# A change to a kernel

A Trainium2 kernel in raw Bass. Each change is traced through the code before it is run; then its result is given, and at the end why.

## The inputs

From the reference program:

~~~python
kernel_name = 'mk_xattn_ffn_d1_seqx_r8_1d647a'
~~~

The reference program's inputs, by name, type and shape:

~~~text
x: float32 [2, 512, 128]
ctx_1024: float32 [2, 77, 128]
L0_xattn_q_w: float32 [128, 128]
L0_xattn_q_b: float32 [128]
L0_xattn_k_w: float32 [128, 128]
L0_xattn_k_b: float32 [128]
L0_xattn_v_w: float32 [128, 128]
L0_xattn_v_b: float32 [128]
L0_xattn_o_w: float32 [128, 128]
L0_xattn_o_b: float32 [128]
L0_ffn_gate_w: float32 [8, 128]
L0_ffn_w_gate: float32 [8, 128, 176]
L0_ffn_w_up: float32 [8, 128, 176]
L0_ffn_w_down: float32 [8, 176, 128]
L0_ffn_sw_gate: float32 [128, 352]
L0_ffn_sw_up: float32 [128, 352]
L0_ffn_sw_down: float32 [352, 128]
~~~

## The kernel

This version passes the check below. Parts that the changes do not touch are left out, as marked.

~~~python
from contextlib import ExitStack
import numpy as np
import concourse.bass as bass
from concourse import mybir
F32 = mybir.dt.float32
F32R = mybir.dt.float32r
BF16 = mybir.dt.bfloat16
ALU = mybir.AluOpType
ACT = mybir.ActivationFunctionType
AX = mybir.AxisListType
P = 128
D = 128
NB = 2
S = 512
S_CTX = 77
WINDOW = 64
H = 16
DH = D // H
E = 8
F = 176
FS = 2 * F
HID = E * F + FS
NCH = -(-HID // P)
NEXP = E * F // P
NSH = NCH - NEXP
NARROW = FS - (NSH - 1) * P
assert NEXP * P == E * F
CW = 3 * P
GT = 4 * P
HALVES = [slice(0, GT // 2), slice(GT // 2, GT)]
LAST = 2 * NCH - 1
POOL_LOW = [NCH - 1, LAST - 1]
LN_EPS = 1e-5
TOP_SCALE = 2.5
TOP_EPS = 1e-20
MASKED = -1e30
TILES = [
    [(0, 0, 128)],
    [(1, 0, 128)],
    [(0, 128, 32), (1, 128, 32), (0, 160, 64)],
    [(0, 224, 128)],
    [(0, 352, 128)],
    [(0, 480, 32), (1, 160, 96)],
    [(1, 256, 128)],
    [(1, 384, 128)],
]
NT = len(TILES)
GROUPS = [[3, 4, 5, 6], [7, 0, 1, 2]]
ATT_ROWS = [128, 128, 64]
NQ = sum(ATT_ROWS)
QCOL = [0, 128, 256]
KEY2 = 128 - WINDOW
NK2 = S_CTX - KEY2
H2 = H // 2
R2 = H2 * NK2
STEPS = [(0, g) for g in range(4)] + [(1, g) for g in range(4)] + [(2, 0)]
def columns(**widths):
    at, found = 0, {}
    for name, w in widths.items():
        found[name] = (at, at + w)
        at += w
    return found, at
C1, C1_W = columns(ident=P, half=8, thr=E * E)
C2, C2_W = columns(cosk=NB * S_CTX, sink=NB * S_CTX, m16=H, m8=H2, valid=1, cosq=NQ, sinq=NQ)
AW, AW_W = columns(ctxT=NB * S_CTX, kw=D, kws=D, vw=D, ctx2T=NB * R2, bias=4, gw=E, qw=D, qws=D, ow=D)
CB_W = P + S_CTX + NK2
def build(nc, x, attw, c1, c2, cbf, sel, rows, wall, out):
    with ExitStack() as ctx:
        def sb(name, shape, dt=F32):
            return ctx.enter_context(nc.sbuf_tensor(name, shape, dt))
        def sem(name):
            return ctx.enter_context(nc.semaphore(name))
# ... lines 73 to 99 left out
        smax2 = sb("smax2", [64, H])
        prob = sb("prob", [P, 8, 4, S_CTX])
        prob2 = sb("prob2", [64, H, NK2])
        probT = sb("probT", [R2, 2, 4 * P])
        rden = sb("rden", [P, 3, H])
        cn = sb("cn", [P, 3, D])
        cT = sb("cT", [P, 3, P])
        lg = sb("lg", [P, 2, 4, E])
        lmax = sb("lmax", [P, 2, 4])
        lexp = sb("lexp", [P, 2, 4, E])
        lsum = sb("lsum", [P, 2, 4])
        lrec = sb("lrec", [P, 2, 4])
        lp = sb("lp", [P, 2, 4, E])
        ldif = sb("ldif", [P, 2, 4, E, E])
        lrank = sb("lrank", [P, 2, 4, E])
        lsel = sb("lsel", [P, 2, 4, E])
        tsum = sb("tsum", [P, 2, 4])
        trec = sb("trec", [P, 2, 4])
        comb = sb("comb", [P, 2, 4, E])
        comb2 = sb("comb2", [P, 2, 4, 2 * E])
        combT = sb("combT", [2 * E, 2, GT], F32R)
        spread = sb("spread", [P, NEXP, GT])
        xT_hi = sb("xT_hi", [P, 2, GT], F32R)
        xT_lo = sb("xT_lo", [P, 2, GT], F32R)
        xrT = sb("xrT", [P, 2, GT])
        sg = sb("sg", [P, 3, GT])
        sc = sb("sc", [P, 3, GT])
        hid = sb("hid", [P, 3, GT])
        hid_hi = sb("hid_hi", [P, 4, GT], F32R)
        hid_lo = sb("hid_lo", [P, 4, GT], F32R)
        last_hid_hi, last_hid_lo = xT_hi[:, 0, :], xT_lo[:, 0, :]
        bank = [ctx.enter_context(nc.psum_tensor(f"bank{i}", [P, 512], F32)) for i in range(8)]
        gate_ps, up_ps, down_ps = bank[0], bank[1:3], bank[3]
        spread_ps = (bank[4], bank[7])
        att = bank[5:8]
        scores_ps = att[0:2]
        pT_ps = [att[2], att[0]]
        ctx_ps = [att[1], bank[4], att[1]]
        TC, PC = 256, 384
        ld_xf, ld_xa, ld_x7 = sem("ld_xf"), sem("ld_xa"), sem("ld_x7")
        ld_attw, ld_c1, ld_c2, ld_cb = sem("ld_attw"), sem("ld_c1"), sem("ld_c2"), sem("ld_cb")
        ld_ob, ld_vb, ld_sel = sem("ld_ob"), sem("ld_vb"), sem("ld_sel")
        W_LOADS = [(0, 1), (1, 3), (3, 6), (6, 10), (10, NCH)]
        ld_w = [sem(f"ld_w{i}") for i in range(len(W_LOADS))]
        stored = sem("stored")
        dve_raw, pool_raw = sem("dve_raw"), sem("pool_raw")
        pool_added = sem("pool_added")
        var_ready, rstd_ready = sem("var_ready"), sem("rstd_ready")
        pool_gw, sel_ready, w_hi_ready = sem("pool_gw"), sem("sel_ready"), sem("w_hi_ready")
        w0_lo_ready, w_lo_ready = sem("w0_lo_ready"), sem("w_lo_ready")
        xn1_ready, xn1T_ps, xn1T_ready = sem("xn1_ready"), sem("xn1T_ps"), sem("xn1T_ready")
        k_ps, v_ps, q_ps = sem("k_ps"), sem("v_ps"), sem("q_ps")
        kT_ready, q_ready = sem("kT_ready"), sem("q_ready")
        kbd_ready = sem("kbd_ready")
        v_ready, v2_ready = sem("v_ready"), sem("v2_ready")
        scores_done, scores_read, prob_ready = sem("scores_done"), sem("scores_read"), sem("prob_ready")
        pT_done, pT_read, ctx_done = sem("pT_done"), sem("pT_read"), sem("ctx_done")
        cn_ready, cT_ps, cT_ready = sem("cn_ready"), sem("cT_ps"), sem("cT_ready")
        o_ps, x1_ready = sem("o_ps"), sem("x1_ready")
        xn_ready = sem("xn_ready")
        xT_ps, xT_hi_ready, xT_lo_ready = sem("xT_ps"), sem("xT_hi_ready"), sem("xT_lo_ready")
        xrT_ps, xrT_ready = sem("xrT_ps"), sem("xrT_ready")
        logit_ps, logit_read, lexp_ready, comb_ready = sem("logit_ps"), sem("logit_read"), sem("lexp_ready"), sem("comb_ready")
        combT_ps, combT_ready, spread_done, spread_ready = (sem(n) for n in ("combT_ps", "combT_ready", "spread_done", "spread_ready"))
        gate_done, silu_done, scaled, up_done = sem("gate_done"), sem("silu_done"), sem("scaled"), sem("up_done")
        hid_done, hi_done, lo_done, down_done = sem("hid_done"), sem("hi_done"), sem("lo_done"), sem("down_done")
        pool_lo = sem("pool_lo")
        last_hid, last_hi, last_lo = sem("last_hid"), sem("last_hi"), sem("last_lo")
        y_ready = sem("y_ready")
        aw = {n: attw_sb[:, a:b] for n, (a, b) in AW.items()}
        cc = {n: c1_sb[:, a:b] for n, (a, b) in C1.items()} | {n: c2_sb[:, a:b] for n, (a, b) in C2.items()}
        ident = cc["ident"]
        identb, mask01, mask2 = cb[:, 0:P], cb[:, P:P + S_CTX], cb[:, P + S_CTX:CB_W]
        nk = NB * S_CTX
        def gate_bank(m):
            return att[0] if m > NCH and (m - NCH) % 2 else gate_ps
        def width(c):
            return NARROW if c == NSH - 1 else P
        def wait_low(engine, m):
            if m in POOL_LOW:
                engine.wait_ge(pool_lo, POOL_LOW.index(m) + 1)
            else:
                engine.wait_ge(lo_done, m + 1 - sum(n < m for n in POOL_LOW))
        def scaled_before(m):
            g, c = divmod(m, NCH)
            return g * NEXP + max(c - NSH, 0)
        def batches(t):
            return [(t, 0, P)] if t < 2 else [(0, 0, 32), (1, 32, 64)]
        block = ctx.enter_context(nc.Block())
        @block.sync
        def _(sp):
            sp.dma_start(xr[:, 3:7, :], x[:, 3:7, :]).then_inc(ld_xf, 16)
            sp.dma_start(c1_sb[:], c1).then_inc(ld_c1, 16)
            sp.dma_start(w[:, 0:1, :], wall[:, 0:1, :]).then_inc(ld_w[0], 16)
            sp.dma_start(c2_sb[:], c2).then_inc(ld_c2, 16)
            for i, (a, b) in list(enumerate(W_LOADS))[1:]:
                sp.dma_start(w[:, a:b, :], wall[:, a:b, :]).then_inc(ld_w[i], 16)
                if i == 1:
                    sp.dma_start(vb[:], rows[1:2, :].partition_broadcast(P)).then_inc(ld_vb, 16)
                if i == 2:
                    sp.dma_start(sel_sb[:], sel).then_inc(ld_sel, 16)
                    sp.dma_start(cb[:], cbf).then_inc(ld_cb, 16)
                if i == 3:
                    sp.dma_start(xr[:, 7:8, :], x[:, 7:8, :]).then_inc(ld_x7, 16)
            for g in range(2):
                for half in range(2):
                    sp.wait_ge(y_ready, 2 * g + half + 1)
                    cols = slice(256 * half, 256 * half + 256)
                    sp.dma_start(out[:, g, cols], xrT[:, g, cols]).then_inc(stored, 16)
            sp.wait_ge(stored, 16 * 4)
        @block.gpsimd
        def _(pool):
            n_raw, n_var = [0], [0]
            def then(ins):
                n_raw[0] += 1
                ins.then_inc(pool_raw, 1)
                pool.wait_ge(pool_raw, n_raw[0])
            def make_rstd(a, b):
                n_var[0] += 1
                pool.wait_ge(var_ready, n_var[0])
                then(nc.gpsimd.tensor_scalar(rstd[:, a:b], mv[:, a:b, 1], LN_EPS, None, ALU.add))
                nc.gpsimd.tensor_tensor(rstd[:, a:b], rstd[:, a:b], cc["half"][:, 0:b - a], ALU.pow).then_inc(rstd_ready, 1)
            def weights_low(c):
                pool.wait_ge(w_hi_ready, c + 1)
                nc.gpsimd.tensor_tensor(w_lo[:, c, :], w[:, c, :], w_hi[:, c, :].bitcast(F32), ALU.subtract).then_inc(w_lo_ready, 1)
            def block_keys(b):
                pool.wait_ge(kT_ready, 1)
                nc.gpsimd.tensor_tensor(kbd[:, b], kT[:, None, b * S_CTX:(b + 1) * S_CTX].to_broadcast([P, H, S_CTX]),
                                        cc["m16"][:, :, None].to_broadcast([P, H, S_CTX]), ALU.mult).then_inc(kbd_ready, 1)
            def block_last_values():
                pool.wait_ge(v_ready, 1)
                m8 = cc["m8"][0:R2, None, :]
                bd = vbd2[:].rearrange("r b j h d -> r (b j) h d")
                nc.gpsimd.tensor_copy(bd[:, :, :, DH], m8.to_broadcast([R2, 2 * NB, H2]))
                nc.gpsimd.tensor_tensor(bd[:, :, :, 0:DH], v2[:].rearrange("r b (j h d) -> r (b j) h d", j=2, h=H2),
                                        m8[:, :, :, None].to_broadcast([R2, 2 * NB, H2, DH]), ALU.mult).then_inc(v2_ready, 1)
            def hidden_low(m):
                pool.wait_ge(hi_done, m + 1)
                pool.wait_ge(down_done, m - 3)
                nc.gpsimd.tensor_tensor(hid_lo[:, m % 4, :], hid[:, m % 3, :], hid_hi[:, m % 4, :].bitcast(F32),
                                        ALU.subtract).then_inc(pool_lo, 1)
            pool.wait_ge(ld_xf, 16)
            pool.wait_ge(ld_ob, 16)
            nc.gpsimd.tensor_tensor(xr[:, 5:7, :], xr[:, 5:7, :], ob[:, None, :].to_broadcast([P, 2, D]), ALU.add).then_inc(pool_added, 1)
            pool.wait_ge(ld_c1, 16)
            make_rstd(3, 7)
            make_rstd(NT, NT + 3)
            pool.wait_ge(ld_attw, 16)
            then(nc.gpsimd.tensor_copy(gw_hl[:, 0:E], aw["gw"]))
            nc.gpsimd.tensor_tensor(gw_hl[:, E:2 * E], aw["gw"], gw_hl[:, 0:E].bitcast(F32), ALU.subtract).then_inc(pool_gw, 1)
            weights_low(1)
            weights_low(2)
            block_keys(0)
            for m in range(2 * NCH):
                c = m % NCH
                if c >= NSH:
                    pool.wait_ge(silu_done, m + 1)
                    pool.wait_ge(spread_ready, scaled_before(m) + 1)
                    if m >= 3:
                        pool.wait_ge(hid_done, m - 2)
                    nc.gpsimd.tensor_tensor(sc[:, m % 3, :], sg[:, m % 3, :], spread[:, c - NSH, :],
                                            ALU.mult).then_inc(scaled, 1)
                for c in SPLIT_AT.get(m, []):
                    weights_low(c)
                if m - 1 in POOL_LOW:
                    hidden_low(m - 1)
                if m == 0:
                    block_keys(1)
                if m == 3:
                    block_last_values()
                if m == 7:
                    make_rstd(7, 8)
                for t in range(3):
                    if m == steps_at("project", t) // 2:
                        make_rstd(t, t + 1)
        @block.scalar
        def _(act):
            act.dma_start(ob[:], rows[0:1, :].partition_broadcast(P)).then_inc(ld_ob, 16)
            act.dma_start(xr[:, 0:3, :], x[:, 0:3, :]).then_inc(ld_xa, 16)
            act.dma_start(attw_sb[:], attw).then_inc(ld_attw, 16)
            def weights_high(c):
                if c in [a for a, _ in W_LOADS]:
                    act.wait_ge(ld_w[[a for a, _ in W_LOADS].index(c)], 16)
                nc.scalar.copy(w_hi[:, c, :], w[:, c, :]).then_inc(w_hi_ready, 1)
            def xT_high(g):
                act.wait_ge(xT_ps, g + 1)
                nc.scalar.copy(xT_hi[:, g, :], att[0][:, :]).then_inc(xT_hi_ready, 1)
            def xrT_copy(g):
                act.wait_ge(xrT_ps, g + 1)
                nc.scalar.copy(xrT[:, g, :], att[2][:, :]).then_inc(xrT_ready, 1)
            def route_exp(g):
                act.wait_ge(logit_read, g + 1)
                nc.scalar.activation(lexp[:, g], lexp[:, g], ACT.Exp).then_inc(lexp_ready, 1)
            def combT_copy(g):
                act.wait_ge(combT_ps, g + 1)
                nc.scalar.copy(combT[:, g, :], spread_ps[0][0:2 * E, :]).then_inc(combT_ready, 1)
            def spread_copy(n):
                act.wait_ge(spread_done, n + 1)
                if n >= NEXP:
                    act.wait_ge(scaled, n - NEXP + 1)
                nc.scalar.copy(spread[:, n % NEXP, :], spread_ps[n % NEXP % 2][:, :]).then_inc(spread_ready, 1)
            def attend_exp(steps):
                for s in steps:
                    p = prob[:, s] if s < 8 else prob2[:]
                    act.wait_ge(scores_read, s + 1)
                    nc.scalar.activation(p, p, ACT.Exp).then_inc(prob_ready, 1)
            def select(n):
                part = slice(SEL_PARTS[n], SEL_PARTS[n + 1])
                act.wait_ge(ld_sel, 16)
                nc.scalar.copy(sel_r[:, part, :], sel_sb[:, part, :]).then_inc(sel_ready, 1)
            def silu(m):
                wc = width(m % NCH)
                act.wait_ge(gate_done, m + 1)
                if m >= 3:
                    act.wait_ge(hid_done, m - 2)
                nc.scalar.activation(sg[0:wc, m % 3, :], gate_bank(m)[0:wc, :], ACT.Silu).then_inc(silu_done, 1)
            def hidden_high(m):
                wc = width(m % NCH)
                act.wait_ge(hid_done, m + 1)
                if m >= 4:
                    act.wait_ge(down_done, m - 3)
                nc.scalar.copy(hid_hi[0:wc, m % 4, :], hid[0:wc, m % 3, :]).then_inc(hi_done, 1)
            def ctxT_copy(t):
                r = ATT_ROWS[t]
                act.wait_ge(cT_ps, t + 1)
                nc.scalar.copy(cT[:, t, 0:r], ctx_ps[t][:, TC:TC + r]).then_inc(cT_ready, 1)
            weights_high(0)
            xT_high(0)
            weights_high(1)
            weights_high(2)
            act.wait_ge(xn1T_ps, 1)
            nc.scalar.copy(xn1T[:], down_ps[:, 0:NQ]).then_inc(xn1T_ready, 1)
            route_exp(0)
            for m in range(2 * NCH):
                if m == EXP_UNIT:
                    attend_exp(range(3, 9))
                if m == NCH:
                    route_exp(1)
                    hidden_high(m - 1)
                silu(m)
                for i in (2 * m, 2 * m + 1):
                    if i == 2 * EXP_UNIT - 1:
                        attend_exp(range(3))
                    spread_at(i, spread_copy)
                    for step, n in ATTENTION.get(i, []):
                        if step == "turn_ctx":
                            ctxT_copy(n)
                if m == NCH - 1:
                    xT_high(1)
                if m in SEL_UNITS:
                    select(SEL_UNITS.index(m))
                for c in SPLIT_AT.get(m, []):
                    weights_high(c)
                if 2 * m + 2 in COMB_AT:
                    combT_copy(m // NCH)
                if m not in (0, NCH):
                    hidden_high(m - 1)
                if m % NCH == 0:
                    xrT_copy(m // NCH)
            for h, cols in enumerate(HALVES):
                act.wait_ge(last_hid, h + 1)
                nc.scalar.copy(last_hid_hi[:, cols], hid[:, LAST % 3, cols]).then_inc(last_hi, 1)
        @block.vector
        def _(dve):
            n_raw, n_rstd = [0], [0]
            def mark(ins):
                n_raw[0] += 1
                ins.then_inc(dve_raw, 1)
                return n_raw[0]
            def then(ins):
                dve.wait_ge(dve_raw, mark(ins))
            def norm_stats(tiles, at):
                for i, t in enumerate(tiles):
                    last = nc.vector.bn_stats(stats[:, at + i, :], xr[:, t, :])
                then(last)
                for i in range(len(tiles)):
                    last = nc.vector.bn_aggr(mv[:, at + i, :], stats[:, at + i, :])
                last.then_inc(var_ready, 1)
            def normalise(tiles, at):
                n_rstd[0] += 1
                dve.wait_ge(rstd_ready, n_rstd[0])
                for i, t in enumerate(tiles):
                    last = nc.vector.tensor_scalar(xn[:, at + i, :], xr[:, t, :], mv[:, at + i, 0:1],
                                                   rstd[:, at + i:at + i + 1], ALU.subtract, ALU.mult)
                    if at < NT:
                        last.then_inc(xn_ready, 1)
                return last
            def add_ob(a, b):
                return nc.vector.tensor_tensor(xr[:, a:b, :], xr[:, a:b, :],
                                               ob[:, None, :].to_broadcast([P, b - a, D]), ALU.add)
            def xT_low(g):
                dve.wait_ge(xT_hi_ready, g + 1)
                nc.vector.tensor_tensor(xT_lo[:, g, :], att[0][:, :], xT_hi[:, g, :].bitcast(F32),
                                        ALU.subtract).then_inc(xT_lo_ready, 1)
            def logit_bank(g):
                return (up_ps[1], att[1])[g][:, 0:8 * E]
            def route_sub(g):
                dve.wait_ge(logit_ps, g + 1)
                then(nc.vector.tensor_reduce(lg[:, g], logit_bank(g).rearrange("p (t s e) -> p t e s", t=4, s=2), AX.X, ALU.add))
                then(nc.vector.tensor_reduce(lmax[:, g, :], lg[:, g], AX.X, ALU.max))
                nc.vector.tensor_tensor(lexp[:, g], lg[:, g], lmax[:, g, :, None].to_broadcast([P, 4, E]),
                                        ALU.subtract).then_inc(logit_read, 1)
            def route(g):
                dve.wait_ge(lexp_ready, g + 1)
                flat = ldif[:, g].rearrange("p t e j -> p t (e j)")
                summed = mark(nc.vector.tensor_reduce(lsum[:, g, :], lexp[:, g], AX.X, ALU.add))
                differ = mark(nc.vector.tensor_tensor(ldif[:, g], lexp[:, g, :, None, :].to_broadcast([P, 4, E, E]),
                                                      lexp[:, g, :, :, None].to_broadcast([P, 4, E, E]), ALU.subtract))
                dve.wait_ge(dve_raw, summed)
                inverse = mark(nc.vector.reciprocal(lrec[:, g, :], lsum[:, g, :]))
                dve.wait_ge(dve_raw, differ)
                before = mark(nc.vector.tensor_tensor(flat, flat, cc["thr"][:, None, :].to_broadcast([P, 4, E * E]), ALU.is_ge))
                dve.wait_ge(dve_raw, inverse)
                nc.vector.tensor_tensor(lp[:, g], lexp[:, g], lrec[:, g, :, None].to_broadcast([P, 4, E]), ALU.mult)
                dve.wait_ge(dve_raw, before)
                then(nc.vector.tensor_reduce(lrank[:, g], ldif[:, g], AX.X, ALU.add))
                then(nc.vector.scalar_tensor_tensor(out=lsel[:, g], in0=lrank[:, g], scalar=1.5, in1=lp[:, g],
                                                    op0=ALU.is_lt, op1=ALU.mult))
                then(nc.vector.tensor_reduce(tsum[:, g, :], lsel[:, g], AX.X, ALU.add))
                then(nc.vector.tensor_scalar(tsum[:, g, :], tsum[:, g, :], TOP_EPS, None, ALU.add))
                then(nc.vector.reciprocal(trec[:, g, :], tsum[:, g, :]))
                then(nc.vector.scalar_tensor_tensor(out=comb[:, g], in0=lsel[:, g], scalar=TOP_SCALE,
                                                    in1=trec[:, g, :, None].to_broadcast([P, 4, E]),
                                                    op0=ALU.mult, op1=ALU.mult))
                then(nc.vector.tensor_copy(comb2[:, g, :, 0:E].bitcast(F32R), comb[:, g]))
                nc.vector.tensor_tensor(comb2[:, g, :, E:2 * E], comb[:, g], comb2[:, g, :, 0:E],
                                        ALU.subtract).then_inc(comb_ready, 1)
            def rope(dst, b, in1, in2, bias1, bias2, cos, sin):
                nc.vector.scalar_tensor_tensor(out=dst, in0=in1, scalar=bias1, in1=cos, op0=ALU.add, op1=ALU.mult)
                then(nc.vector.scalar_tensor_tensor(out=b, in0=in2, scalar=bias2, in1=sin, op0=ALU.add, op1=ALU.mult))
                return nc.vector.tensor_tensor(dst, dst, b, ALU.add)
            def keys():
                dve.wait_ge(k_ps, 1)
                dve.wait_ge(ld_c2, 16)
                rope(kT[:], k2[:], att[1][:, 0:nk], att[1][:, nk:2 * nk],
                     aw["bias"][:, 2:3], aw["bias"][:, 3:4], cc["cosk"], cc["sink"]).then_inc(kT_ready, 1)
            def queries():
                dve.wait_ge(q_ps, 1)
                rope(qT[:], q2[:], down_ps[:, 0:NQ], att[0][:, 0:NQ],
                     aw["bias"][:, 0:1], aw["bias"][:, 1:2], cc["cosq"], cc["sinq"]).then_inc(q_ready, 1)
            def values():
                dve.wait_ge(v_ps, 1)
                dve.wait_ge(ld_vb, 16)
                nc.vector.tensor_tensor(v2[:], spread_ps[0][0:R2, NB * D:2 * NB * D].rearrange("k (b d) -> k b d", b=NB),
                                        vb[0:R2, None, :].to_broadcast([R2, NB, D]), ALU.add)
                for b in range(NB):
                    last = nc.vector.tensor_tensor(
                        vaug[:, b, :, 0:DH],
                        spread_ps[0][0:S_CTX, b * D:(b + 1) * D].rearrange("k (h d) -> k h d", h=H),
                        vb[0:S_CTX, :].rearrange("k (h d) -> k h d", h=H), ALU.add)
                last.then_inc(v_ready, 1)
            def softmax_max(s):
                dve.wait_ge(scores_done, s + 1)
                if s < 8:
                    sc_ = scores_ps[s % 2][:, 0:4 * S_CTX].rearrange("q (h k) -> q h k", h=4)
                    top, dst, shape = smax[:, s, :], prob[:, s], [P, 4, S_CTX]
                else:
                    sc_ = scores_ps[s % 2][0:64, 0:H * NK2].rearrange("q (h k) -> q h k", h=H)
                    top, dst, shape = smax2[:], prob2[:], [64, H, NK2]
                then(nc.vector.tensor_reduce(top, sc_, AX.X, ALU.max))
                nc.vector.tensor_tensor(dst, sc_, top[:, :, None].to_broadcast(shape), ALU.subtract).then_inc(scores_read, 1)
            def probT_copy(p):
                dve.wait_ge(pT_done, p + 1)
                if p >= 2:
                    dve.wait_ge(ctx_done, p - 1)
                r, n = (S_CTX, 4 * P) if p < 8 else (R2, 2 * 64)
                nc.vector.tensor_copy(probT[0:r, p % 2, 0:n], pT_ps[p % 2][0:r, 0:n]).then_inc(pT_read, 1)
            def ctx_norm(t):
                r = ATT_ROWS[t]
                dve.wait_ge(ctx_done, (4, 8, 9)[t])
                cv = ctx_ps[t][0:r, 0:H * (DH + 1)].rearrange("q (h d) -> q h d", h=H)
                then(nc.vector.reciprocal(rden[0:r, t, :], cv[:, :, DH]))
                nc.vector.tensor_tensor(cn[0:r, t, :].rearrange("q (h d) -> q h d", h=H), cv[:, :, 0:DH],
                                        rden[0:r, t, :, None].to_broadcast([r, H, DH]), ALU.mult).then_inc(cn_ready, 1)
            def add_attention(t):
                r = ATT_ROWS[t]
                dve.wait_ge(o_ps, t + 1)
                scalar = 1.0 if t < 2 else cc["valid"][0:r, :]
                ins = nc.vector.scalar_tensor_tensor(out=xr[0:r, t, :], in0=ctx_ps[t][0:r, PC:PC + D], scalar=scalar,
                                                     in1=xr[0:r, t, :], op0=ALU.mult, op1=ALU.add)
                ins.then_inc(x1_ready, 1)
                dve.wait_ge(x1_ready, t + 1)
                norm_stats([t], t)
            def hidden(m):
                g, c = divmod(m, NCH)
                wc = width(c)
                if c >= NSH:
                    dve.wait_ge(scaled, scaled_before(m) + 1)
                else:
                    dve.wait_ge(silu_done, m + 1)
                dve.wait_ge(up_done, m + 1)
                if m >= 3:
                    dve.wait_ge(hi_done, m - 2)
                    wait_low(dve, m - 3)
                s = (sc if c >= NSH else sg)[0:wc, m % 3, :]
                nc.vector.tensor_tensor(hid[0:wc, m % 3, :], s, up_ps[m % 2][0:wc, :], ALU.mult).then_inc(hid_done, 1)
            def hidden_low(m):
                wc = width(m % NCH)
                dve.wait_ge(hi_done, m + 1)
                if m >= 4:
                    dve.wait_ge(down_done, m - 3)
                nc.vector.tensor_tensor(hid_lo[0:wc, m % 4, :], hid[0:wc, m % 3, :],
                                        hid_hi[0:wc, m % 4, :].bitcast(F32), ALU.subtract).then_inc(lo_done, 1)
            def hidden_last():
                m, s = LAST, LAST % 3
                dve.wait_ge(scaled, 2 * NEXP)
                dve.wait_ge(up_done, m + 1)
                dve.wait_ge(hi_done, m - 2)
                wait_low(dve, m - 3)
                for cols in HALVES:
                    nc.vector.tensor_tensor(hid[:, s, cols], sc[:, s, cols], up_ps[m % 2][:, cols], ALU.mult).then_inc(last_hid, 1)
                for h, cols in enumerate(HALVES):
                    dve.wait_ge(last_hi, h + 1)
                    nc.vector.tensor_tensor(last_hid_lo[:, cols], hid[:, s, cols], last_hid_hi[:, cols].bitcast(F32),
                                            ALU.subtract).then_inc(last_lo, 1)
            def finish(g):
                dve.wait_ge(down_done, NCH * (g + 1))
                dve.wait_ge(xrT_ready, g + 1)
                for half in range(2):
                    cols = slice(256 * half, 256 * half + 256)
                    nc.vector.tensor_tensor(xrT[:, g, cols], down_ps[:, cols], xrT[:, g, cols], ALU.add).then_inc(y_ready, 1)
            nc.vector.memset(vaug[:], 1.0)
            dve.wait_ge(ld_xf, 16)
            dve.wait_ge(ld_ob, 16)
            added = mark(add_ob(3, 5))
            dve.wait_ge(dve_raw, added)
            for t in range(3, 7):
                if t == 5:
                    dve.wait_ge(pool_added, 1)
                last = nc.vector.bn_stats(stats[:, t, :], xr[:, t, :])
            then(last)
            for t in range(3, 7):
                last = nc.vector.bn_aggr(mv[:, t, :], stats[:, t, :])
            last.then_inc(var_ready, 1)
            dve.wait_ge(ld_xa, 16)
            norm_stats([0, 1, 2], NT)
            normalise([3, 4, 5, 6], 3)
            dve.wait_ge(w_hi_ready, 1)
            nc.vector.tensor_tensor(w_lo[:, 0, :], w[:, 0, :], w_hi[:, 0, :].bitcast(F32),
                                    ALU.subtract).then_inc(w0_lo_ready, 1)
            normalise([0, 1, 2], NT).then_inc(xn1_ready, 1)
            xT_low(0)
            keys()
            route_sub(0)
            dve.wait_ge(xn1_ready, 1)
            add_ob(0, 3)
            values()
            route(0)
            for m in range(2 * NCH):
                g, c = divmod(m, NCH)
                if m == NCH:
                    route(1)
                if m == NCH + 2:
                    finish(0)
                for i in (2 * m, 2 * m + 1):
                    for step, n in ATTENTION.get(i - 2, []):
                        if step == "project":
                            normalise([n], n)
                    for step, n in ATTENTION.get(i, []):
                        if step == "scores":
                            softmax_max(n)
                        if step == "turn_probs":
                            probT_copy(n)
                        if step == "context" and n in (3, 7, 8):
                            ctx_norm(min(n // 4, 2))
                        if step == "project":
                            add_attention(n)
                if m == 9:
                    normalise([7], 7)
                if m == LAST:
                    hidden_last()
                    break
                if m == LAST - 1:
                    hidden_low(m - 1)
                hidden(m)
                if m == NCH - 2:
                    xT_low(1)
                if m == NCH - 1:
                    route_sub(1)
                if m not in (0, NCH, LAST - 1):
                    hidden_low(m - 1)
                if m == 0:
                    queries()
                if m == 7:
                    dve.wait_ge(ld_x7, 16)
                    then(add_ob(7, 8))
                    norm_stats([7], 7)
            finish(1)
        @block.tensor
        def _(pe):
            def turn_x(g):
                for i, t in enumerate(GROUPS[g]):
                    pe.wait_ge(xn_ready, 4 * g + i + 1)
                    last = nc.tensor.transpose(att[0][:, i * P:(i + 1) * P], xn[:, t, :], ident)
                last.then_inc(xT_ps, 1)
            def turn_xr(g):
                for i, t in enumerate(GROUPS[g]):
                    last = nc.tensor.transpose(att[2][:, i * P:(i + 1) * P], xr[:, t, :], ident)
                last.then_inc(xrT_ps, 1)
            def logits(g):
                bl = (up_ps[1], att[1])[g]
                pe.wait_ge(xT_lo_ready, g + 1)
                for i in range(4):
                    o, c = bl[:, 2 * i * E:2 * (i + 1) * E], slice(i * P, (i + 1) * P)
                    nc.tensor.matmul(o, xT_hi[:, g, c], gw_hl[:], start=True, stop=False)
                    last = nc.tensor.matmul(o, xT_lo[:, g, c], gw_hl[:], start=False, stop=True)
                last.then_inc(logit_ps, 1)
            def turn_comb(g):
                pe.wait_ge(comb_ready, g + 1)
                if g == 0:
                    pe.wait_ge(v_ready, 1)
                for i in range(4):
                    last = nc.tensor.transpose(spread_ps[0][0:2 * E, i * P:(i + 1) * P], comb2[:, g, i, :], ident)
                last.then_inc(combT_ps, 1)
            def spread_comb(n):
                g, c = divmod(n, NEXP)
                if c == 0:
                    pe.wait_ge(combT_ready, g + 1)
                    pe.wait_ge(xrT_ready, g + 1)
                if c >= 2:
                    pe.wait_ge(spread_ready, n - 1)
                if g == 0 and c in SEL_PARTS:
                    pe.wait_ge(sel_ready, SEL_PARTS.index(c) + 1)
                nc.tensor.matmul(spread_ps[c % 2][:, :], sel_r[:, c, :], combT[:, g, :], start=True, stop=True).then_inc(spread_done, 1)
            def product(dst, c, cols, g, done):
                wh, wl = w_hi[:, c, cols], w_lo[:, c, cols]
                nc.tensor.matmul(dst, wh, xT_hi[:, g, :], start=True, stop=False)
                nc.tensor.matmul(dst, wh, xT_lo[:, g, :], start=False, stop=False)
                nc.tensor.matmul(dst, wl, xT_hi[:, g, :], start=False, stop=True).then_inc(done, 1)
            def gate(m):
                g, c = divmod(m, NCH)
                wc = width(c)
                if m == 0:
                    pe.wait_ge(w0_lo_ready, 1)
                elif g == 0:
                    pe.wait_ge(w_lo_ready, c)
                if c == 0:
                    pe.wait_ge(xT_lo_ready, g + 1)
                if 1 <= m <= NCH:
                    pe.wait_ge(silu_done, m)
                elif m > NCH + 1:
                    pe.wait_ge(silu_done, m - 1)
                product(gate_bank(m)[0:wc, :], c, slice(0, wc), g, gate_done)
            def up(m):
                g, c = divmod(m, NCH)
                wc = width(c)
                if m == 1:
                    pe.wait_ge(logit_read, 1)
                if m >= 2:
                    pe.wait_ge(hid_done, m - 1)
                product(up_ps[m % 2][0:wc, :], c, slice(P, P + wc), g, up_done)
            def down(m):
                down_high(m)
                down_low(m)
            def down_high(m):
                c = m % NCH
                wc = width(c)
                wh, wl = w_hi[0:wc, c, 2 * P:3 * P], w_lo[0:wc, c, 2 * P:3 * P]
                if m == 0:
                    pe.wait_ge(q_ready, 1)
                if m == NCH:
                    pe.wait_ge(y_ready, 2)
                pe.wait_ge(hi_done, m + 1)
                for wx in (wh, wl):
                    nc.tensor.matmul(down_ps[:, :], wx, hid_hi[0:wc, m % 4, :], start=(c == 0 and wx is wh), stop=False)
            def down_low(m):
                c = m % NCH
                wc = width(c)
                wait_low(pe, m)
                nc.tensor.matmul(down_ps[:, :], w_hi[0:wc, c, 2 * P:3 * P], hid_lo[0:wc, m % 4, :],
                                 start=False, stop=(c == NCH - 1)).then_inc(down_done, 1)
            def down_end():
                down_high(LAST - 1)
                wh, wl = w_hi[:, NCH - 1, 2 * P:3 * P], w_lo[:, NCH - 1, 2 * P:3 * P]
                for h, cols in enumerate(HALVES):
                    pe.wait_ge(last_hi, h + 1)
                    for wx in (wh, wl):
                        nc.tensor.matmul(down_ps[:, cols], wx, last_hid_hi[:, cols], start=False, stop=False, skip_group_check=True)
                down_low(LAST - 1)
                pe.wait_ge(last_lo, 2)
                nc.tensor.matmul(down_ps[:, :], wh, last_hid_lo, start=False, stop=True).then_inc(down_done, 1)
            def scores(s):
                t, g = STEPS[s]
                dst = scores_ps[s % 2]
                if s == 0:
                    pe.wait_ge(ld_cb, 16)
                    pe.wait_ge(kbd_ready, 1)
                    pe.wait_ge(q_ready, 1)
                if s == 4:
                    pe.wait_ge(kbd_ready, 2)
                if s >= 2:
                    pe.wait_ge(scores_read, s - 1)
                if t < 2:
                    nc.tensor.matmul(dst[:, 0:4 * S_CTX], identb, mask01[:, None, :].to_broadcast([P, 4, S_CTX]),
                                     start=True, stop=False, skip_group_check=True)
                    nc.tensor.matmul(dst[:, 0:4 * S_CTX], qT[:, QCOL[t]:QCOL[t] + P],
# ... lines 696 to 704 left out
            def turn_probs(p):
                pe.wait_ge(prob_ready, p + 1 if p < 8 else 9)
                if p == 0:
                    pe.wait_ge(scores_read, 9)
# ... lines 709 to 711 left out
                if p < 8:
                    for hh in range(4):
                        last = nc.tensor.transpose(pT_ps[p % 2][0:S_CTX, hh * P:(hh + 1) * P], prob[:, p, hh, :], ident)
                else:
                    for j in range(2):
                        last = nc.tensor.transpose(pT_ps[p % 2][0:R2, j * 64:(j + 1) * 64],
                                                   prob2[:, j * H2:(j + 1) * H2, :].rearrange("q h k -> q (h k)"), ident[0:64, 0:64])
                last.then_inc(pT_done, 1)
            def context(p):
                t = min(p // 4, 2)
                pe.wait_ge(pT_read, p + 1)
                if p == 8:
                    pe.wait_ge(x1_ready, 1)
                    pe.wait_ge(v2_ready, 1)
                    for b, q0, q1_ in batches(t):
                        for j in range(2):
                            w_ = H2 * (DH + 1)
                            last = nc.tensor.matmul(ctx_ps[t][q0:q1_, j * w_:(j + 1) * w_],
                                                    probT[0:R2, p % 2, j * 64 + q0:j * 64 + q1_],
                                                    vbd2[:, b, j].rearrange("r h d -> r (h d)"), start=True, stop=True)
                else:
                    for hh in range(4):
                        h = 4 * (p % 4) + hh
# ... lines 735 to 738 left out
            def turn_ctx(t):
                r = ATT_ROWS[t]
                pe.wait_ge(cn_ready, t + 1)
                nc.tensor.transpose(ctx_ps[t][:, TC:TC + r], cn[0:r, t, :], ident[0:r, 0:r]).then_inc(cT_ps, 1)
            def project_out(t):
                r = ATT_ROWS[t]
                pe.wait_ge(cT_ready, t + 1)
                nc.tensor.matmul(ctx_ps[t][0:r, PC:PC + D], cT[:, t, 0:r], aw["ow"], start=True, stop=True).then_inc(o_ps, 1)
# ... lines 747 to 764 left out
            for m in range(2 * NCH):
                g, c = divmod(m, NCH)
                for i in (2 * m, 2 * m + 1):
                    if i in COMB_AT:
                        turn_comb(g)
                    if i % 2 == 0:
                        gate(m)
                    else:
                        up(m)
                    if i == 1:
# ... lines 775 to 791 left out
SPLIT_AT = {0: [3, 4], 3: [5], 4: [6], 5: [7, 8], 7: [9], 8: [10], 9: [11], 10: [12, 13]}
COMB_AT = [4, 2 * NCH + 4]
SEL_PARTS = [0, 3, 7, NEXP]
SEL_UNITS = [0, 1, 3]
SPREAD_AT = [[5, 6, 6, 7, 7, 8, 9, 9, 10, 11, 12],
             [5, 6, 7, 8, 9, 10, 11, 12, 13, 14, 15]]
EXP_UNIT = 7
SCORES_AT = [7, 8, 8, 9, 10, 10, 11, 12, 12]
ATTENTION = {i: [("scores", n) for n in range(9) if SCORES_AT[n] == i] for i in SCORES_AT} | {
# ... lines 801 to 811 left out
def steps_at(step, n):
    return [i for i, steps in ATTENTION.items() if (step, n) in steps][0]
def spread_at(i, spread_one):
    g, j = divmod(i, 2 * NCH)
    for e, at in enumerate(SPREAD_AT[g]):
        if at == j:
            spread_one(g * NEXP + e)
def positions(tile):
    return np.concatenate([np.arange(p, p + n) for _, p, n in TILES[tile]])
def rope_tables(pos, scale):
    half = DH // 2
    freqs = np.float32(1.0) / np.float32(10000.0) ** (np.arange(half, dtype=np.float32) / np.float32(half))
    ang = pos.astype(np.float32)[None, :] * freqs[:, None]
    cos, sin = np.cos(ang), np.sin(ang)
    cos = np.tile(np.concatenate([cos, cos]), (H, 1)) * scale
    sin = np.tile(np.concatenate([-sin, sin]), (H, 1)) * scale
    return cos.astype(np.float32), sin.astype(np.float32)
def constants():
    c1 = np.zeros((P, C1_W), np.float32)
    c2 = np.zeros((P, C2_W), np.float32)
    def put(name, value):
        dst, where = (c1, C1) if name in C1 else (c2, C2)
        a, b = where[name]
        dst[:, a:b] = value
# ... lines 836 to 840 left out
    cos, sin = rope_tables(np.tile(np.arange(S_CTX), NB), 1.0)
# ... lines 842 to 852 left out
    def mask(pos, keys):
        return np.where((keys[None, :] <= pos[:, None]) & (keys[None, :] >= pos[:, None] - WINDOW), 0.0, MASKED)
# ... lines 855 to 859 left out
    sel = (np.tile(np.arange(E), 2)[:, None, None] == feature[None] // F).astype(np.float32)
    return c1, c2, cbf, sel
def kernel(**inputs):
# ... lines 863 to 879 left out
    def features(experts, shared):
        flat = np.concatenate([shared, np.zeros((D, NCH * P - HID), np.float32), experts.transpose(1, 0, 2).reshape(D, E * F)], axis=1)
        return flat.reshape(D, NCH, P)
# ... lines 883 to 892 left out
    args = [nc.dram_tensor(n, v.shape, mybir.dt.from_np(v.dtype), kind="ExternalInput").ap() for n, v in arrays.items()]
    args.append(nc.dram_tensor("outT", (D, 2, 4 * P), F32, kind="ExternalOutput").ap())
# ... lines 895 to 906 left out
~~~

## The check

Each version is built for the chip and then run in the instruction-level simulator with its race detector on. The run must end, and the outputs must be finite and agree with the reference within bounds. A version can fail by a data race, a semaphore race, a deadlock, NaN or inf, wrong values, a read of memory that it has not written, or a refusal by the build. The simulator fills memory that was never written with NaN and refuses most reads of bytes that still belong to an earlier tile.

## Change 1, to the kernel above

~~~diff
--- before.py
+++ after.py
@@ -29,7 +29,6 @@
 GT = 4 * P
 HALVES = [slice(0, GT // 2), slice(GT // 2, GT)]
 LAST = 2 * NCH - 1
-POOL_LOW = [NCH - 1, LAST - 1]
 LN_EPS = 1e-5
 TOP_SCALE = 2.5
 TOP_EPS = 1e-20
@@ -124,7 +123,7 @@
         xrT = sb("xrT", [P, 2, GT])
         sg = sb("sg", [P, 3, GT])
         sc = sb("sc", [P, 3, GT])
-        hid = sb("hid", [P, 3, GT])
+        last_hid_sb = sb("last_hid_sb", [P, GT])
         hid_hi = sb("hid_hi", [P, 4, GT], F32R)
         hid_lo = sb("hid_lo", [P, 4, GT], F32R)
         last_hid_hi, last_hid_lo = xT_hi[:, 0, :], xT_lo[:, 0, :]
@@ -163,7 +162,6 @@
         combT_ps, combT_ready, spread_done, spread_ready = (sem(n) for n in ("combT_ps", "combT_ready", "spread_done", "spread_ready"))
         gate_done, silu_done, scaled, up_done = sem("gate_done"), sem("silu_done"), sem("scaled"), sem("up_done")
         hid_done, hi_done, lo_done, down_done = sem("hid_done"), sem("hi_done"), sem("lo_done"), sem("down_done")
-        pool_lo = sem("pool_lo")
         last_hid, last_hi, last_lo = sem("last_hid"), sem("last_hi"), sem("last_lo")
         y_ready = sem("y_ready")
         aw = {n: attw_sb[:, a:b] for n, (a, b) in AW.items()}
@@ -175,11 +173,6 @@
             return att[0] if m > NCH and (m - NCH) % 2 else gate_ps
         def width(c):
             return NARROW if c == NSH - 1 else P
-        def wait_low(engine, m):
-            if m in POOL_LOW:
-                engine.wait_ge(pool_lo, POOL_LOW.index(m) + 1)
-            else:
-                engine.wait_ge(lo_done, m + 1 - sum(n < m for n in POOL_LOW))
         def scaled_before(m):
             g, c = divmod(m, NCH)
             return g * NEXP + max(c - NSH, 0)
@@ -233,11 +226,6 @@
                 nc.gpsimd.tensor_copy(bd[:, :, :, DH], m8.to_broadcast([R2, 2 * NB, H2]))
                 nc.gpsimd.tensor_tensor(bd[:, :, :, 0:DH], v2[:].rearrange("r b (j h d) -> r (b j) h d", j=2, h=H2),
                                         m8[:, :, :, None].to_broadcast([R2, 2 * NB, H2, DH]), ALU.mult).then_inc(v2_ready, 1)
-            def hidden_low(m):
-                pool.wait_ge(hi_done, m + 1)
-                pool.wait_ge(down_done, m - 3)
-                nc.gpsimd.tensor_tensor(hid_lo[:, m % 4, :], hid[:, m % 3, :], hid_hi[:, m % 4, :].bitcast(F32),
-                                        ALU.subtract).then_inc(pool_lo, 1)
             pool.wait_ge(ld_xf, 16)
             pool.wait_ge(ld_ob, 16)
             nc.gpsimd.tensor_tensor(xr[:, 5:7, :], xr[:, 5:7, :], ob[:, None, :].to_broadcast([P, 2, D]), ALU.add).then_inc(pool_added, 1)
@@ -261,8 +249,6 @@
                                             ALU.mult).then_inc(scaled, 1)
                 for c in SPLIT_AT.get(m, []):
                     weights_low(c)
-                if m - 1 in POOL_LOW:
-                    hidden_low(m - 1)
                 if m == 0:
                     block_keys(1)
                 if m == 3:
@@ -318,7 +304,7 @@
                 act.wait_ge(hid_done, m + 1)
                 if m >= 4:
                     act.wait_ge(down_done, m - 3)
-                nc.scalar.copy(hid_hi[0:wc, m % 4, :], hid[0:wc, m % 3, :]).then_inc(hi_done, 1)
+                nc.scalar.copy(hid_hi[0:wc, m % 4, :], up_ps[m % 2][0:wc, :]).then_inc(hi_done, 1)
             def ctxT_copy(t):
                 r = ATT_ROWS[t]
                 act.wait_ge(cT_ps, t + 1)
@@ -358,7 +344,7 @@
                     xrT_copy(m // NCH)
             for h, cols in enumerate(HALVES):
                 act.wait_ge(last_hid, h + 1)
-                nc.scalar.copy(last_hid_hi[:, cols], hid[:, LAST % 3, cols]).then_inc(last_hi, 1)
+                nc.scalar.copy(last_hid_hi[:, cols], last_hid_sb[:, cols]).then_inc(last_hi, 1)
         @block.vector
         def _(dve):
             n_raw, n_rstd = [0], [0]
@@ -488,29 +474,24 @@
                 else:
                     dve.wait_ge(silu_done, m + 1)
                 dve.wait_ge(up_done, m + 1)
-                if m >= 3:
-                    dve.wait_ge(hi_done, m - 2)
-                    wait_low(dve, m - 3)
                 s = (sc if c >= NSH else sg)[0:wc, m % 3, :]
-                nc.vector.tensor_tensor(hid[0:wc, m % 3, :], s, up_ps[m % 2][0:wc, :], ALU.mult).then_inc(hid_done, 1)
+                nc.vector.tensor_tensor(up_ps[m % 2][0:wc, :], up_ps[m % 2][0:wc, :], s, ALU.mult).then_inc(hid_done, 1)
             def hidden_low(m):
                 wc = width(m % NCH)
                 dve.wait_ge(hi_done, m + 1)
                 if m >= 4:
                     dve.wait_ge(down_done, m - 3)
-                nc.vector.tensor_tensor(hid_lo[0:wc, m % 4, :], hid[0:wc, m % 3, :],
+                nc.vector.tensor_tensor(hid_lo[0:wc, m % 4, :], up_ps[m % 2][0:wc, :],
                                         hid_hi[0:wc, m % 4, :].bitcast(F32), ALU.subtract).then_inc(lo_done, 1)
             def hidden_last():
                 m, s = LAST, LAST % 3
                 dve.wait_ge(scaled, 2 * NEXP)
                 dve.wait_ge(up_done, m + 1)
-                dve.wait_ge(hi_done, m - 2)
-                wait_low(dve, m - 3)
                 for cols in HALVES:
-                    nc.vector.tensor_tensor(hid[:, s, cols], sc[:, s, cols], up_ps[m % 2][:, cols], ALU.mult).then_inc(last_hid, 1)
+                    nc.vector.tensor_tensor(last_hid_sb[:, cols], up_ps[m % 2][:, cols], sc[:, s, cols], ALU.mult).then_inc(last_hid, 1)
                 for h, cols in enumerate(HALVES):
                     dve.wait_ge(last_hi, h + 1)
-                    nc.vector.tensor_tensor(last_hid_lo[:, cols], hid[:, s, cols], last_hid_hi[:, cols].bitcast(F32),
+                    nc.vector.tensor_tensor(last_hid_lo[:, cols], last_hid_sb[:, cols], last_hid_hi[:, cols].bitcast(F32),
                                             ALU.subtract).then_inc(last_lo, 1)
             def finish(g):
                 dve.wait_ge(down_done, NCH * (g + 1))
@@ -548,6 +529,7 @@
             for m in range(2 * NCH):
                 g, c = divmod(m, NCH)
                 if m == NCH:
+                    hidden_low(m - 1)
                     route(1)
                 if m == NCH + 2:
                     finish(0)
@@ -567,16 +549,15 @@
                 if m == 9:
                     normalise([7], 7)
                 if m == LAST:
+                    hidden_low(m - 1)
                     hidden_last()
                     break
-                if m == LAST - 1:
-                    hidden_low(m - 1)
                 hidden(m)
                 if m == NCH - 2:
                     xT_low(1)
                 if m == NCH - 1:
                     route_sub(1)
-                if m not in (0, NCH, LAST - 1):
+                if m not in (0, NCH):
                     hidden_low(m - 1)
                 if m == 0:
                     queries()
@@ -646,7 +627,7 @@
                 if m == 1:
                     pe.wait_ge(logit_read, 1)
                 if m >= 2:
-                    pe.wait_ge(hid_done, m - 1)
+                    pe.wait_ge(lo_done, m - 1)
                 product(up_ps[m % 2][0:wc, :], c, slice(P, P + wc), g, up_done)
             def down(m):
                 down_high(m)
@@ -665,7 +646,7 @@
             def down_low(m):
                 c = m % NCH
                 wc = width(c)
-                wait_low(pe, m)
+                pe.wait_ge(lo_done, m + 1)
                 nc.tensor.matmul(down_ps[:, :], w_hi[0:wc, c, 2 * P:3 * P], hid_lo[0:wc, m % 4, :],
                                  start=False, stop=(c == NCH - 1)).then_inc(down_done, 1)
             def down_end():
~~~

### Trace

1. Inventory of the diff, in order.
 - `POOL_LOW`, `pool_lo`, `wait_low` and the Pool `hidden_low` with its call are removed. The hidden low parts now all come from the DVE, those of units 0 to 26 on `lo_done`.
 - SBUF `hid` [P,3,GT] is replaced by `last_hid_sb` [P,GT].
 - ACT `hidden_high` reads `up_ps[m % 2]` (bank1 or bank2). The last ACT copies read `last_hid_sb`.
 - DVE `hidden` writes `up_ps[m % 2]` in place, without its `hi_done`/low waits. `hidden_low` reads that bank. `hidden_last` writes `last_hid_sb`.
 - DVE loop: `hidden_low(13)` now precedes `route(1)`, `hidden_low(26)` precedes `hidden_last`, and `hidden_low(25)` follows `hidden(26)`.
 - PE `up(m)` waits `lo_done >= m-1` instead of `hid_done >= m-1`. `down_low` waits `lo_done >= m+1`.

2. Constants. HID = 8*176+352 = 1760, so NCH = 14, NEXP = 11, NSH = 3, NARROW = 1760-1408-256 = 96 and LAST = 27. The removed Pool units were 13 and 26. SBUF use falls by two 2 KiB slots per partition, so there is no space question.

3. Operand legality. `hidden` takes one PSUM tensor and one SBUF tensor and writes fp32 to PSUM. The Trainium skill's PSUM page allows VectorE at most one PSUM tensor input and wants 4-byte writes; both hold. `hidden_low` has one PSUM and one SBUF input. ACT reads PSUM, which is allowed. The Pool engine, which cannot access PSUM, no longer has any instruction on the hidden values: its `hidden_low` is gone, and `scaled` uses only `sg`, `spread` and `sc`, all in SBUF.

4. Does `lo_done` count units in order? DVE trips: m=1 gives low(0), and so on to m=13 giving low(12). m=14 gives low(13) at the top and none below, since `m not in (0, NCH)` excludes 14. m=15 gives low(14), m=26 gives low(25), and m=27 gives low(26) before `hidden_last`. That is 27 increments in order from one engine, so `lo_done >= m+1` means unit m exactly, and `down_low(26)` waits for 27. Unit 27 uses `last_lo`. No wait on `pool_lo` survives. No count is ambiguous.

5. Can `up(m)` overwrite a hidden value still in use? up(2) writes bank1 and waits `lo_done >= 1`, which is low(0). low(0) waited `hi_done >= 1`, so the ACT read is over too. up(15) waits for 14, which is low(13). up(27) waits for 26, which is low(25), the last reader of bank2. up(1) has no low wait but waits `logit_read` for the logits in bank2, and no hidden value was there before. Write-after-read is closed.

6. Is the in-place write ordered? `hidden(m)` waits `up_done >= m+1`, after all three products. The DVE write raises `hid_done`. ACT waits `hid_done >= m+1`, copies, and raises `hi_done`. DVE `hidden_low` waits `hi_done >= m+1`. So its same-engine read is behind a semaphore chain and does not depend on the drain. The instruction reads and writes identical addresses. Tensor_tensor has no 2-port mode, so the partial-overlap hazard of the second port does not arise.

7. Bank collisions. While ACT reads bank m%2 for hi(m), the DVE may run hidden(m+1), in the other bank. hidden(m+2) needs up(m+2), which needs low(m). PE up(m+1) is in the other bank. Logits for g=1 use att[1]. `down_ps` and the gate banks are disjoint from banks 1 and 2. No pair shares a bank unordered.

8. The removed `hidden` waits protected `hid` slots; does `sg`/`sc` reuse rely on them? `silu(m)` and Pool `scaled` wait `hid_done >= m-2`, which covers hidden(m-3), the reader of the same slot, or, for the `sg` slot of a routed unit, the Pool multiply that hidden(m-3) has waited for on `scaled`. `hid_hi[m % 4]` and `hid_lo[m % 4]` still wait `down_done >= m-3`. The width-96 unit (c=2) uses `0:wc` on every access, so no stale rows are read.

9. The last unit. `hidden_last` writes both halves of `last_hid_sb` before ACT reads them behind `last_hid`. The DVE reads them again behind `last_hi`. The ACT loop runs hidden_high(26) at m=27 before those copies, so the DVE's low(26) ahead of `hidden_last` has its `hi_done` 27. PE `down_end` takes down_high(26), then `last_hi`, then down_low(26); low(26) does not wait for `down_end`, as it needs only `down_done >= 23`. That closes.

10. Deadlock in the steady state. up(m) now needs low(m-2), which sits in DVE trip m-1 after hidden(m-1). It also needs hi(m-2), late in ACT trip m-1, after silu(m-1) and the copies at i = 2m-2 and 2m-1. Those need gate(m-1), up(m-1) and PE work scheduled for slots up to 2m-1. `combT_copy` can need turn_comb at slot 2m, which stands before gate(m). All precede up(m) at slot 2m+1. low(m-2) also needs `down_done >= m-5`, i.e. down(m-6). The call sites of `down` are among the left-out PE lines; `finish(0)` at m=16 needs down(13), which fits a short lag.

11. The turn of the group. DVE trip 13 runs hidden(13), `route_sub(1)`, low(12). Trip 14 waits hi(13), which ACT issues after `route_exp(1)`; that waits `logit_read` 2, already raised by route_sub(1). No cycle. low(13) before `route(1)` is satisfied.

12. The tightest place is DVE trip 12: hidden(12), then `xT_low(1)`, then low(11). up(13) now waits `lo_done >= 12`, which is low(11). `xT_low(1)` needs ACT `xT_high(1)`, in ACT trip 13 after silu(13). silu(13) needs only gate(13), which precedes up(13). `xT_high(1)` also needs `xT_ps >= 2` from turn_x(1). If turn_x(1) stood after up(13), this would be a cycle: up(13), low(11), xT_low(1), xT_high(1), turn_x(1). Its call is in the left-out lines. ACT takes `xT_high(1)` directly after silu(13) and ahead of hidden_high(12), which fits a turn between gate(13) and up(13) but does not prove it.

13. Start of the loop. low(0) in DVE trip 1 follows `queries()` and hi(0), the latter after `xrT_copy(0)`. up(2) at slot 5 therefore needs the query projection and turn_xr(0) earlier. Those calls are also left out (`if i == 1:` is followed by omitted lines); `spread_comb(0)`, also at slot 5, needs `xrT_ready`, so an earlier turn is consistent.

14. Weighing. Arithmetic is unchanged, counts agree, and bank reuse is ordered. The riskiest new access is the PE overwrite of a bank holding hidden values, closed by `pe.wait_ge(lo_done, m - 1)`. The remaining risk is a hang through step 12 if the unseen turn_x(1) follows up(13). The printed lines show no failure, so the forecast is a pass, with deadlock as the alternative.

Verdict before the run: it passes the check (chance of passing: 73 in 100).

### Result

The version passed the check. It also gave the right result on a Trainium2 chip.

## Why change 1 passed

A near version failed with a data race:

~~~text
PsumBankConflict: PSUM bank conflict (core 0): Activation READ(bank2) and the earlier DVE WRITE(bank2) both use PSUM bank 2, partitions 0-31, and nothing orders them: the earlier instruction is DVE instruction #175 and engine Activation is only synchronized with DVE instructions through #174.
Prior Instruction I-907 : DVE TensorTensor out=[dt.float32@bank2_set+256:[[512, 128], [1, 256]]] in=[dt.float32@bank2_set+256:[[512, 128], [1, 256]], dt.float32@sc_set+256:[[1536, 128], [1, 256]]] op=AluOpType.mult  update:S[last_hid]++1
[cut]
~~~

From that version to this one:

~~~diff
--- before.py
+++ after.py
@@ -124,4 +124,5 @@
         sg = sb("sg", [P, 3, GT])
         sc = sb("sc", [P, 3, GT])
+        last_hid_sb = sb("last_hid_sb", [P, GT])
         hid_hi = sb("hid_hi", [P, 4, GT], F32R)
         hid_lo = sb("hid_lo", [P, 4, GT], F32R)
@@ -344,5 +345,5 @@
             for h, cols in enumerate(HALVES):
                 act.wait_ge(last_hid, h + 1)
-                nc.scalar.copy(last_hid_hi[:, cols], up_ps[LAST % 2][:, cols]).then_inc(last_hi, 1)
+                nc.scalar.copy(last_hid_hi[:, cols], last_hid_sb[:, cols]).then_inc(last_hi, 1)
         @block.vector
         def _(dve):
@@ -488,8 +489,8 @@
                 dve.wait_ge(up_done, m + 1)
                 for cols in HALVES:
-                    nc.vector.tensor_tensor(up_ps[m % 2][:, cols], up_ps[m % 2][:, cols], sc[:, s, cols], ALU.mult).then_inc(last_hid, 1)
+                    nc.vector.tensor_tensor(last_hid_sb[:, cols], up_ps[m % 2][:, cols], sc[:, s, cols], ALU.mult).then_inc(last_hid, 1)
                 for h, cols in enumerate(HALVES):
                     dve.wait_ge(last_hi, h + 1)
-                    nc.vector.tensor_tensor(last_hid_lo[:, cols], up_ps[m % 2][:, cols], last_hid_hi[:, cols].bitcast(F32),
+                    nc.vector.tensor_tensor(last_hid_lo[:, cols], last_hid_sb[:, cols], last_hid_hi[:, cols].bitcast(F32),
                                             ALU.subtract).then_inc(last_lo, 1)
             def finish(g):
~~~

The easiest place to break was the last unit, which is worked in two column halves. `hidden_last` issues both multiplies before any `last_hi` wait, while ACT starts its first copy at `act.wait_ge(last_hid, h + 1)` with h = 0. The second DVE multiply may therefore still be running. In this version it writes `last_hid_sb[:, cols]`, and ACT copies the other half of that SBUF tensor, so in the last unit ACT does not touch `up_ps[LAST % 2]`, which is bank 2.

The near version multiplied in place in `up_ps[m % 2][:, cols]`, and ACT read that bank. The message names DVE instruction #175, I-907, writing bank 2 from column 256, with ACT synchronized only through #174. The pair is thus ACT's first-half copy, which waits only for `last_hid` at 1, against the second-half multiply. Their columns differ, yet the checker forbids it because they share the bank and partitions. The PSUM page gives the same rule: order by bank and quadrant, not by address.

The other units are whole-width. ACT waits `hid_done`, DVE `hidden_low` waits `hi_done`, and PE `pe.wait_ge(lo_done, m - 1)` keeps `up(m)` off the bank until its last reader is done.

The trace in hindsight. The forecast was right. Steps 5 to 7 close the whole-width bank reuse; step 9 passes over the half-width hazard without naming the shared bank.

Step 9, "writes both halves of `last_hid_sb` before ACT reads them", is false: ACT's first copy needs only `last_hid` at 1, so the second half may still be being written. Separate SBUF columns make that harmless.

Step 10, "sits in DVE trip m-1 after hidden(m-1)", is false for m = 15: low(13) stands at the top of trip 14, before `route(1)` and hidden(14). Its "late in ACT trip m-1, after silu(m-1)" is false there too: ACT runs `hidden_high(13)` at the top of trip 14, before `silu(14)`.

Step 12, "silu(13) needs only gate(13)", leaves out a wait: `silu` also waits `hid_done >= 11`. That is hidden(10), which the DVE runs before trip 12, so the argument stands.

Steps 10, 12 and 13 rested partly on left-out PE calls. The result settles their hang doubts, including the place of turn_x(1). Step 14 ranks the PE overwrite riskiest; the near run points to the split last unit.

To carry over. When an intermediate moves into PSUM and one unit is processed in column halves by two engines, check each half's wait against the other half's access to the same bank. Disjoint columns do not separate them, whereas disjoint columns of an SBUF tensor do.
